# A change to a kernel

A Trainium2 kernel in Tile. Each change is traced through the code before it is run; then its result is given, and at the end why.

## The inputs

From the reference program:

~~~python
kernel_name = 'mk_sandwich_d1_jaxref_r8_cf1b76'
~~~

The reference program's inputs, by name, type and shape:

~~~text
L0_attn_x: float32 [16, 256, 256]
L0_attn_W_Q: float32 [16, 256, 128]
L0_attn_W_K: float32 [16, 256, 128]
L0_attn_W_V: float32 [16, 256, 128]
L0_attn_W_O: float32 [16, 128, 256]
L0_attn_b_Q: float32 [16, 128]
L0_attn_b_K: float32 [16, 128]
L0_attn_b_V: float32 [16, 128]
L0_attn_b_O: float32 [256]
L0_ffn_gate_W_packed: int32 [2048, 128]
L0_ffn_gate_scales: float32 [2048, 8]
L0_ffn_up_W_packed: int32 [2048, 128]
L0_ffn_up_scales: float32 [2048, 8]
L0_ffn_down_W_packed: int32 [256, 1024]
L0_ffn_down_scales: float32 [256, 64]
~~~

## The kernel

This version passes the check below.

~~~python
import math
from collections import deque
from contextlib import ExitStack
import concourse.bass as bass
import concourse.tile as tile
from concourse import mybir
from concourse._compat import with_exitstack
from concourse.masks import make_identity
F32 = mybir.dt.float32
F32R = mybir.dt.float32r
I32 = mybir.dt.int32
AF = mybir.ActivationFunctionType
ALU = mybir.AluOpType
B, S, D, H, E, FF = 16, 256, 256, 16, 128, 2048
P = 128
NT = B * S
TB = 512
NBLK = NT // TB
NG = 8
BIG = 1.0e30
EPS = 1e-5
@with_exitstack
def kernel_body(
    ctx: ExitStack,
    tc: tile.TileContext,
    x: bass.AP,
    wq: bass.AP,
    wk: bass.AP,
    wv: bass.AP,
    wo: bass.AP,
    bq: bass.AP,
    bk: bass.AP,
    bv: bass.AP,
    bo: bass.AP,
    gp: bass.AP,
    gs: bass.AP,
    up: bass.AP,
    us: bass.AP,
    dp: bass.AP,
    ds: bass.AP,
    out: bass.AP,
):
    nc = tc.nc
    qscale = -1.0 / math.sqrt(E)
    const = ctx.enter_context(tc.tile_pool(name="const", bufs=1))
    res = ctx.enter_context(tc.tile_pool(name="res", bufs=1))
    wp = ctx.enter_context(tc.tile_pool(name="w", bufs=2))
    work = ctx.enter_context(tc.tile_pool(name="work", bufs=2))
    small = ctx.enter_context(tc.tile_pool(name="small", bufs=4))
    dram = ctx.enter_context(tc.tile_pool(name="dram", bufs=1, space=bass.MemoryType.DRAM))
    ps = ctx.enter_context(tc.tile_pool(name="ps", bufs=1, space=bass.MemoryType.PSUM))
    def f(ap):
        return ap.bitcast(F32)
    ident = const.tile([P, P], F32, name="ident")
    make_identity(nc, ident)
    mask = const.tile([P, 2 * P], F32, name="mask")
    nc.gpsimd.memset(mask, 0.0)
    nc.gpsimd.affine_select(
        out=mask[:, P:], in_=mask[:, P:], pattern=[[-1, P]],
        compare_op=ALU.is_ge, fill=BIG, base=0, channel_multiplier=1,
    )
    mhalf = const.tile([P, 4], F32, name="mhalf")
    nc.gpsimd.memset(mhalf, -0.5)
    bqk = const.tile([P, 3, H], F32, name="bqk")
    nc.sync.dma_start(bqk[:, 0, :], bq)
    nc.sync.dma_start(bqk[:, 1, :], bk)
    nc.sync.dma_start(bqk[:, 2, :], bv)
    bqs = const.tile([P, H], F32, name="bqs")
    nc.vector.tensor_scalar_mul(bqs, bqk[:, 0, :], qscale)
    bob = const.tile([P, D], F32, name="bob")
    nc.sync.dma_start(bob, bo.unsqueeze(0).to_broadcast([P, D]))
    x1d = dram.tile([NT, D], F32, name="x1d")
    xT = {}
    xT2 = set()
    acc = {}
    urgent, idle = deque(), deque()
    turn = [0]
    def step(jobs):
        while jobs:
            try:
                next(jobs[0])
                return
            except StopIteration:
                jobs.popleft()
    def tick(every=2):
        turn[0] += 1
        step(urgent)
        if turn[0] % every == 0:
            step(idle)
    def finish(jobs):
        while jobs:
            step(jobs)
    def half(t, b, hf):
        r = b * TB + hf * S
        return t[r : r + S, :].rearrange("(t p) d -> p t d", p=P)
    def ln_stats(src):
        n = src.shape[1]
        st = small.tile([P, 2, 6], F32, tag="st", name="st")
        mv = small.tile([P, 2, 2], F32, tag="mv", name="mv")
        rs = small.tile([P, 2], F32, tag="rs", name="rs")
        for t in range(n):
            nc.vector.bn_stats(st[:, t, :], src[:, t, :])
        for t in range(n):
            nc.vector.bn_aggr(mv[:, t, :], st[:, t, :])
        nc.gpsimd.tensor_scalar(rs[:, :n], mv[:, :n, 1], EPS, 1.0, ALU.add, ALU.mult)
        nc.gpsimd.tensor_tensor(rs[:, :n], rs[:, :n], mhalf[:, :n], ALU.pow)
        return mv, rs
    def ln_apply(dst, src, mv, rs, strided=False):
        for t in range(src.shape[1]):
            i = src[:, t, :]
            o = dst[:, t, :]
            if strided:
                i = i.rearrange("p (h two) -> p two h", two=2)
                o = o.rearrange("p (two h) -> p two h", two=2)
            nc.vector.tensor_scalar(
                o, i, mv[:, t, 0:1], rs[:, t : t + 1], ALU.subtract, ALU.mult
            )
    def to_xT(b, hf, xn):
        tp = ps.tile([P, 2, S], F32, tag="tpa", name="tpx")
        for kt in range(2):
            for t in range(2):
                nc.tensor.transpose(
                    tp[:, kt, t * P : (t + 1) * P], xn[:, t, kt * P : (kt + 1) * P], ident
                )
        if hf == 0:
            xT[b] = res.tile([P, 2, 2, TB], F32R, tag=f"xT{b}", name=f"xT{b}")
        cols = slice(hf * S, (hf + 1) * S)
        hi, lo = xT[b][:, 0, :, cols], xT[b][:, 1, :, cols]
        nc.scalar.copy(hi, tp)
        nc.vector.tensor_tensor(lo, tp, f(hi), ALU.subtract)
    def ln1(b):
        for hf in range(2):
            xs = work.tile([P, 2, D], F32, tag="xs", name="xs", bufs=3)
            nc.sync.dma_start(xs, half(x, b, hf))
            mv, rs = ln_stats(xs)
            yield
            yield
            xn = work.tile([P, 2, D], F32, tag="xn", name="xn")
            ln_apply(xn, xs, mv, rs)
            yield
            to_xT(b, hf, xn)
            yield
    W = {}
    RAW = {}
    def w_load(g, n):
        src = {"q": wq, "k": wk, "v": wv, "o": wo}[n]
        raw = work.tile([P, 512], F32, tag="raw", name=f"raw{n}", bufs=4)
        nc.sync.dma_start(raw, src[g])
        RAW[g, n] = raw
    def w_split(g, n):
        raw = RAW.pop((g, n))
        w = wp.tile([P, 2, 512], F32R, tag=f"w{n}", name=f"w{n}", bufs=2)
        c = qscale if n == "q" else 1.0
        nc.scalar.activation(w[:, 0], raw, AF.Copy, scale=c)
        nc.vector.scalar_tensor_tensor(w[:, 1], raw, c, f(w[:, 0]), ALU.mult, ALU.subtract)
        W[n, g] = w.rearrange("p s (k c) -> p s k c", k=2)
    PASSES = ((0, 0), (0, 1), (1, 0))
    def mm3(o, terms, start=True, stop=True):
        n = 3 * len(terms)
        i = 0
        for lhs, rhs in terms:
            for a, c in PASSES:
                nc.tensor.matmul(o, lhs(a), rhs(c), start=start and i == 0, stop=stop and i == n - 1)
                i += 1
    Q, K, V, PR, PT, Z, SC = {}, {}, {}, {}, {}, {}, {}
    def st_qk(u):
        g, b, j = u
        h = 2 * g + j
        xt = xT[b]
        cols = slice(j * E, (j + 1) * E)
        pk = ps.tile([P, TB], F32, tag="pj", name="pk", bufs=3)
        mm3(pk, [(lambda a, kt=kt: W["k", g][:, a, kt, cols], lambda c, kt=kt: xt[:, c, kt, :]) for kt in range(2)])
        kh = work.tile([P, TB], F32R, tag="kh", name="kh")
        kl = work.tile([P, TB], F32R, tag="kl", name="kl")
        kr = work.tile([P, 2, P], F32, tag="kr", name="kr")
        bias = bqk[:, 1, h : h + 1]
        nc.scalar.activation(kh, pk, AF.Identity, bias=bias)
        nc.scalar.activation(kr, pk.rearrange("p (a c) -> p a c", a=2)[:, :, 0:P], AF.Identity, bias=bias)
        nc.vector.scalar_tensor_tensor(kl, pk, bias, f(kh), ALU.add, ALU.subtract)
        K[u] = (kh, kl, kr)
        pq = ps.tile([P, TB], F32, tag="pj", name="pq", bufs=3)
        mm3(pq, [(lambda a, kt=kt: W["q", g][:, a, kt, cols], lambda c, kt=kt: xt[:, c, kt, :]) for kt in range(2)])
        qh = work.tile([P, 2, P], F32R, tag="qh", name="qh")
        ql = work.tile([P, 2, P], F32R, tag="ql", name="ql")
        qr = work.tile([P, 2, P], F32, tag="qr", name="qr")
        bias = bqs[:, h : h + 1]
        pq2 = pq.rearrange("p (a c) -> p a c", a=2)
        nc.scalar.activation(qh, pq2[:, :, P:], AF.Identity, bias=bias)
        nc.scalar.activation(qr, pq2[:, :, 0:P], AF.Identity, bias=bias)
        nc.vector.scalar_tensor_tensor(ql, pq2[:, :, P:], bias, f(qh), ALU.add, ALU.subtract)
        Q[u] = (qh, ql, qr)
    def st_v(g, b, hf):
        xt = xT[b]
        pv = ps.tile([P, 2, 2 * E], F32, tag="pj", name="pv", bufs=3)
        for bi in range(2):
            tok = slice(bi * S + hf * P, bi * S + hf * P + P)
            mm3(pv[:, bi, :], [(lambda a, kt=kt: xt[:, a, kt, tok], lambda c, kt=kt: W["v", g][:, c, kt, :]) for kt in range(2)])
        if hf == 0:
            vh = work.tile([P, 2, 2 * E], F32R, tag="vh", name="vh")
            vl = work.tile([P, 2, 2 * E], F32R, tag="vl", name="vl")
            nc.scalar.copy(vh, pv)
            nc.vector.tensor_tensor(vl, pv, f(vh), ALU.subtract)
            V[g, b] = [vh, vl, None]
        else:
            vr = work.tile([P, 2, 2 * E], F32, tag="vr", name="vr")
            nc.vector.tensor_copy(vr, pv)
            V[g, b][2] = vr
    def st_s(u):
        qh, ql, qr = Q.pop(u)
        kh, kl, kr = K.pop(u)
        pr = work.tile([P, 2, 3, P], F32, tag="pr", name="pr")
        mn = small.tile([P, 2, 2], F32, tag="mn", name="mn")
        sm = small.tile([P, 2, 2], F32, tag="sm", name="sm")
        rc = small.tile([P, 2, 2], F32, tag="rc", name="rc")
        for bi in range(2):
            sc = ps.tile([P, 3 * P], F32, tag="sc", name="sc", bufs=2)
            ks = slice(bi * S, (bi + 1) * S)
            nc.tensor.matmul(sc[:, 0:P], qr[:, bi, :], kr[:, bi, :], start=True, stop=True)
            mm3(sc[:, P:], [(lambda a: (qh, ql)[a][:, bi, :], lambda c: (kh, kl)[c][:, ks])])
            for q, cs in ((0, slice(0, P)), (1, slice(P, 3 * P))):
                nc.vector.tensor_tensor_reduce(
                    sc[:, cs], sc[:, cs], mask[:, 2 * P - (cs.stop - cs.start) :], scale=1.0, scalar=3.0e38,
                    op0=ALU.add, op1=ALU.min, accum_out=mn[:, bi, q : q + 1],
                )
            prf = pr[:, bi].rearrange("p a c -> p (a c)")
            for q, cs in ((0, slice(0, P)), (1, slice(P, 3 * P))):
                nc.scalar.activation(
                    prf[:, cs], sc[:, cs], AF.Exp, bias=mn[:, bi, q : q + 1], scale=-1.0,
                    accum_out=sm[:, bi, q : q + 1],
                )
            nc.vector.reciprocal(rc[:, bi, :], sm[:, bi, :])
            for q, cs in ((0, slice(0, P)), (1, slice(P, 3 * P))):
                nc.gpsimd.tensor_scalar(
                    prf[:, cs], prf[:, cs], rc[:, bi, q : q + 1], 1.0, ALU.mult, ALU.mult
                )
        PR[u] = pr
    def st_t(u):
        pr = PR.pop(u)
        ta = ps.tile([P, 2, S], F32, tag="tpa", name="ta")
        tb = ps.tile([P, 2, P], F32, tag="tpb", name="tb")
        for bi in range(2):
            for c in range(2):
                nc.tensor.transpose(ta[:, bi, c * P : (c + 1) * P], pr[:, bi, c, :], ident)
        for bi in range(2):
            nc.tensor.transpose(tb[:, bi, :], pr[:, bi, 2, :], ident)
        ph = work.tile([P, 2, S], F32R, tag="ph", name="ph")
        pl = work.tile([P, 2, S], F32R, tag="pl", name="pl")
        pt = work.tile([P, 2, P], F32, tag="pt", name="pt")
        nc.scalar.copy(ph, ta)
        nc.vector.tensor_tensor(pl, ta, f(ph), ALU.subtract)
        nc.scalar.copy(pt, tb)
        PT[u] = (ph, pl, pt)
    def st_z(u):
        g, b, j = u
        ph, pl, pt = PT.pop(u)
        vh, vl, vr = V[g, b]
        e = slice(j * E, (j + 1) * E)
        pz = ps.tile([P, TB], F32, tag="pz", name="pz")
        for bi in range(2):
            o = pz[:, bi * S : (bi + 1) * S]
            mm3(o, [(lambda a: (vh, vl)[a][:, bi, e], lambda c: (ph, pl)[c][:, bi, :])], stop=False)
            nc.tensor.matmul(o[:, P:], vr[:, bi, e], pt[:, bi, :], start=False, stop=True)
        zh = work.tile([P, TB], F32R, tag="zh", name="zh", bufs=3)
        zl = work.tile([P, TB], F32R, tag="zl", name="zl", bufs=3)
        bias = bqk[:, 2, 2 * g + j : 2 * g + j + 1]
        nc.scalar.activation(zh, pz, AF.Identity, bias=bias)
        nc.vector.scalar_tensor_tensor(zl, pz, bias, f(zh), ALU.add, ALU.subtract)
        Z[u] = (zh, zl)
    def st_o(g, b, half):
        z = [Z[g, b, j] for j in range(2)]
        po = ps.tile([P, 2, D], F32, tag="pj", name="po", bufs=3)
        for t in range(2):
            tok = slice((2 * half + t) * P, (2 * half + t + 1) * P)
            mm3(po[:, t, :], [(lambda a, j=j: z[j][a][:, tok], lambda c, j=j: W["o", g][:, c, j, :]) for j in range(2)])
        if half == 0 and g == 0:
            acc[b] = res.tile([P, 4, D], F32, tag=f"acc{b}", name=f"acc{b}")
        a = acc[b][:, 2 * half : 2 * half + 2, :]
        nc.vector.tensor_tensor(a, po, bob.unsqueeze(1).to_broadcast([P, 2, D]) if g == 0 else a, ALU.add)
        if half == 1:
            for j in range(2):
                del Z[g, b, j]
            if g == NG - 1:
                urgent.append(mid(b))
    def mid(b):
        for hf in range(2):
            a = acc[b][:, 2 * hf : 2 * hf + 2, :]
            xs = work.tile([P, 2, D], F32, tag="xs", name="xs", bufs=3)
            nc.sync.dma_start(xs, half(x, b, hf))
            mv, rs = ln_stats(a)
            yield
            yield
            ln_apply(a, a, mv, rs)
            nc.gpsimd.tensor_tensor(xs, xs, a, ALU.add)
            nc.sync.dma_start(half(x1d, b, hf), xs)
            yield
            yield
            mv, rs = ln_stats(xs)
            yield
            yield
            xn = work.tile([P, 2, D], F32, tag="xn", name="xn")
            ln_apply(xn, xs, mv, rs, strided=True)
            yield
            to_xT(b, hf, xn)
            yield
        xT2.add(b)
    FW = {}
    FSRC = {"g": (gp, gs, "wq", 2), "u": (up, us, "wk", 2), "d": (dp, ds, "wo", 2)}
    def f_prep(g, n):
        psrc, ssrc, tag, bufs = FSRC[n]
        c = work.tile([P, 2, 256], I32, tag="raw", name="codes", bufs=4)
        pk = work.tile([P, 256], I32, tag="raw", name="packed", bufs=4)
        sc = work.tile([P, 256], F32, tag="vh", name="scales")
        nc.sync.dma_start(pk, psrc[g])
        nc.sync.dma_start(sc, ssrc[g].unsqueeze(1).to_broadcast([8, 16, 256]))
        nc.vector.tensor_scalar(c[:, 0, :], pk, 15, None, ALU.bitwise_and)
        nc.vector.tensor_scalar(c[:, 1, :], pk, 4, 15, ALU.arith_shift_right, ALU.bitwise_and)
        yield
        sg = work.tile([P, 2, 256], F32, tag="vl", name="sg")
        nc.vector.tensor_scalar(sg, c, 8.0, -2.0, ALU.is_ge, ALU.mult)
        nc.vector.tensor_scalar(c, c, 7, None, ALU.bitwise_and)
        yield
        v = work.tile([P, 2, 256], F32, tag="vr", name="v")
        t = work.tile([P, 2, 256], F32, tag="raw", name="t", bufs=4)
        nc.vector.tensor_scalar(t, c, 4.0, 0.5, ALU.max, ALU.mult)
        nc.vector.scalar_tensor_tensor(v, c, 0.5, t, ALU.mult, ALU.add)
        yield
        nc.vector.tensor_scalar(t, c, 6.0, 8.0, ALU.max, ALU.subtract)
        nc.gpsimd.tensor_tensor(v, v, t, ALU.add)
        yield
        nc.vector.scalar_tensor_tensor(v, sg, 1.0, v, ALU.add, ALU.mult)
        nc.gpsimd.tensor_tensor(v, v, sc.unsqueeze(1).to_broadcast([P, 2, 256]), ALU.mult)
        yield
        w = wp.tile([P, 2, 2, 256], F32R, tag=tag, name=f"w{n}", bufs=bufs)
        nc.scalar.copy(w[:, 0], v)
        yield
        nc.gpsimd.tensor_tensor(w[:, 1], v, f(w[:, 0]), ALU.subtract)
        FW[n, g] = w
        yield
    I = {}
    def st_gu(g, b, c):
        xt = xT[b]
        cols = slice(c * P, (c + 1) * P)
        pg = ps.tile([P, TB], F32, tag="pj", name="pg", bufs=3)
        mm3(pg, [(lambda a, kt=kt: FW["g", g][:, a, kt, cols], lambda s, kt=kt: xt[:, s, kt, :]) for kt in range(2)])
        pu = ps.tile([P, TB], F32, tag="sc", name="pu", bufs=2)
        mm3(pu, [(lambda a, kt=kt: FW["u", g][:, a, kt, cols], lambda s, kt=kt: xt[:, s, kt, :]) for kt in range(2)])
        ge = work.tile([P, TB], F32, tag="kh", name="ge")
        nc.scalar.activation(ge, pg, AF.Gelu_apprx_tanh)
        it = work.tile([P, TB], F32, tag="kl", name="it")
        nc.vector.tensor_tensor(it, pu, ge, ALU.mult)
        th, tl, bufs = (("zh", "zl", 3), ("ph", "pl", 2))[c]
        ih = work.tile([P, TB], F32R, tag=th, name="ih", bufs=bufs)
        il = work.tile([P, TB], F32R, tag=tl, name="il", bufs=bufs)
        nc.scalar.copy(ih, it)
        nc.vector.tensor_tensor(il, it, f(ih), ALU.subtract)
        I[g, b, c] = (ih, il)
    def st_d(g, b, half):
        i = [I[g, b, c] for c in range(2)]
        po = ps.tile([P, 2, D], F32, tag=("tpb", "pz")[half], name="pd")
        for t in range(2):
            tok = slice((2 * half + t) * P, (2 * half + t + 1) * P)
            mm3(po[:, t, :], [(lambda a, c=c: i[c][a][:, tok], lambda s, c=c: FW["d", g][:, s, c, :]) for c in range(2)])
        if half == 0 and g == 0:
            acc[b] = res.tile([P, 4, D], F32, tag=f"acc{b}", name=f"facc{b}")
        a = acc[b][:, 2 * half : 2 * half + 2, :]
        if g == 0:
            nc.vector.tensor_copy(a, po)
        else:
            nc.vector.tensor_tensor(a, po, a, ALU.add)
        if half == 1 and g == NG - 1:
            urgent.append(end(b))
    def end(b):
        for hf in range(2):
            a = acc[b][:, 2 * hf : 2 * hf + 2, :]
            xs = work.tile([P, 2, D], F32, tag="xs", name="x1", bufs=3)
            nc.sync.dma_start(xs, half(x1d, b, hf))
            mv, rs = ln_stats(a)
            yield
            yield
            ln_apply(a, a, mv, rs)
            nc.gpsimd.tensor_tensor(xs, xs, a, ALU.add)
            nc.sync.dma_start(half(out, b, hf), xs)
            yield
    units = [(g, b, j) for g in range(NG) for b in range(NBLK) for j in range(2)]
    N = len(units)
    pairs = [(g, b) for g in range(NG) for b in range(NBLK)]
    def split(g, n):
        w_split(g, n)
        yield
    for n in "kqvo":
        w_load(0, n)
    urgent.append(ln1(0))
    finish(urgent)
    for n in "kqvo":
        w_split(0, n)
    urgent.append(ln1(1))
    for i in range(-2, N + 1):
        p = i // 2
        if i % 2 == 0 and 0 <= p < len(pairs):
            g, b = pairs[p]
            if g == 0 and b + 2 < NBLK:
                urgent.append(ln1(b + 2))
            if g + 1 < NG:
                if b == 0:
                    for n in "kqvo":
                        w_load(g + 1, n)
                if 2 <= b < 6:
                    idle.append(split(g + 1, "kqvo"[b - 2]))
            elif b < 3:
                idle.append(f_prep(0, "gud"[b]))
        if i + 1 >= 0 and i + 1 < N:
            st_s(units[i + 1])
            tick()
        odd = i % 2 == 1
        fills = [None, None]
        if not odd and p - 1 >= 0:
            fills = [lambda hf=hf: st_o(*pairs[p - 1], hf) for hf in range(2)]
        if odd and p + 1 < len(pairs):
            fills = [lambda hf=hf: st_v(*pairs[p + 1], hf) for hf in range(2)]
        if fills[0]:
            fills[0]()
            tick()
        if 0 <= i < N:
            st_z(units[i])
            tick()
        if i + 2 < N:
            st_qk(units[i + 2])
            tick()
            tick()
        if fills[1]:
            fills[1]()
            tick()
        if i + 1 >= 0 and i + 1 < N:
            st_t(units[i + 1])
            tick()
    finish(idle)
    for i in range(len(pairs) + 1):
        if i < len(pairs):
            g, b = pairs[i]
            if b == 0:
                finish(idle)
            if g + 1 < NG and b < 3:
                idle.append(f_prep(g + 1, "gud"[b]))
            while b not in xT2:
                step(urgent)
            st_gu(g, b, 0)
            tick(1)
        if i > 0:
            st_d(*pairs[i - 1], 0)
            tick(1)
        if i < len(pairs):
            st_gu(g, b, 1)
            tick(1)
        if i > 0:
            st_d(*pairs[i - 1], 1)
            tick(1)
    finish(urgent)
_OUTS = [((NT, D), "float32")]
def kernel(**inputs):
    import numpy as np
    import concourse.bacc as bacc
    from concourse.bass_utils import run_bass_kernel_spmd
    a = {n.removeprefix("L0_"): np.asarray(v) for n, v in inputs.items()}
    def heads(w):
        return w.reshape(NG, 2, 2, P, E).transpose(0, 3, 2, 1, 4).reshape(NG, P, 512)
    def rows(w):
        return w.reshape(NG, P, 2, P).transpose(0, 3, 2, 1).reshape(NG, P, 256)
    def row_scales(s):
        return s.reshape(NG, P, 2, 8).transpose(0, 3, 2, 1).reshape(NG, 8, 256)
    laid = {
        "x": a["attn_x"].reshape(NT, D),
        "wq": heads(a["attn_W_Q"]),
        "wk": heads(a["attn_W_K"]),
        "wv": heads(a["attn_W_V"]),
        "wo": a["attn_W_O"].reshape(NG, 2, E, D).transpose(0, 2, 1, 3).reshape(NG, P, 512),
        "bq": a["attn_b_Q"].T,
        "bk": a["attn_b_K"].T,
        "bv": a["attn_b_V"].T,
        "bo": a["attn_b_O"],
        "gp": rows(a["ffn_gate_W_packed"]),
        "gs": row_scales(a["ffn_gate_scales"]),
        "up": rows(a["ffn_up_W_packed"]),
        "us": row_scales(a["ffn_up_scales"]),
        "dp": a["ffn_down_W_packed"].reshape(D, NG, P).transpose(1, 2, 0),
        "ds": a["ffn_down_scales"].reshape(D, NG, 8).transpose(1, 2, 0),
    }
    nc = bacc.Bacc("TRN2", target_bir_lowering=False, num_devices=1)
    arrays, args = {}, []
    for name, v in laid.items():
        v = np.ascontiguousarray(v)
        arrays[f"in_{name}"] = v
        args.append(nc.dram_tensor(f"in_{name}", v.shape, mybir.dt.from_np(v.dtype), kind="ExternalInput").ap())
    for i, (shape, dtype) in enumerate(_OUTS):
        dt = mybir.dt.from_np(np.dtype(dtype))
        args.append(nc.dram_tensor(f"out_{i}", shape, dt, kind="ExternalOutput").ap())
    with tile.TileContext(nc) as tc:
        kernel_body(tc, *args)
    r = run_bass_kernel_spmd(nc, [arrays], core_ids=[0])
    return r.results[0]["out_0"].reshape(B, S, D)
~~~

## The check

Each version is built for the chip and then run in the instruction-level simulator with its race detector on. The run must end, and the outputs must be finite and agree with the reference within bounds. A version can fail by a data race, a semaphore race, a deadlock, NaN or inf, wrong values, a read of memory that it has not written, or a refusal by the build. The simulator fills memory that was never written with NaN and refuses most reads of bytes that still belong to an earlier tile. Tile gives a tile its slot at its first write; tiles of one tag take their slots in the order in which the code first writes them, while other ready work may be reordered; a deadlock over slots is found when the kernel is built.

## Change 1, to the kernel above

~~~diff
--- before.py
+++ after.py
@@ -46,7 +46,7 @@
     res = ctx.enter_context(tc.tile_pool(name="res", bufs=1))
     wp = ctx.enter_context(tc.tile_pool(name="w", bufs=2))
     work = ctx.enter_context(tc.tile_pool(name="work", bufs=2))
-    small = ctx.enter_context(tc.tile_pool(name="small", bufs=4))
+    small = ctx.enter_context(tc.tile_pool(name="small", bufs=3))
     dram = ctx.enter_context(tc.tile_pool(name="dram", bufs=1, space=bass.MemoryType.DRAM))
     ps = ctx.enter_context(tc.tile_pool(name="ps", bufs=1, space=bass.MemoryType.PSUM))
     def f(ap):
@@ -62,13 +62,8 @@
     mhalf = const.tile([P, 4], F32, name="mhalf")
     nc.gpsimd.memset(mhalf, -0.5)
     bqk = const.tile([P, 3, H], F32, name="bqk")
-    nc.sync.dma_start(bqk[:, 0, :], bq)
-    nc.sync.dma_start(bqk[:, 1, :], bk)
-    nc.sync.dma_start(bqk[:, 2, :], bv)
     bqs = const.tile([P, H], F32, name="bqs")
-    nc.vector.tensor_scalar_mul(bqs, bqk[:, 0, :], qscale)
     bob = const.tile([P, D], F32, name="bob")
-    nc.sync.dma_start(bob, bo.unsqueeze(0).to_broadcast([P, D]))
     x1d = dram.tile([NT, D], F32, name="x1d")
     xT = {}
     xT2 = set()
@@ -93,30 +88,30 @@
     def half(t, b, hf):
         r = b * TB + hf * S
         return t[r : r + S, :].rearrange("(t p) d -> p t d", p=P)
-    def ln_stats(src):
-        n = src.shape[1]
-        st = small.tile([P, 2, 6], F32, tag="st", name="st")
-        mv = small.tile([P, 2, 2], F32, tag="mv", name="mv")
-        rs = small.tile([P, 2], F32, tag="rs", name="rs")
+    def ln_stats(srcs):
+        n = len(srcs)
+        st = small.tile([P, 4, 6], F32, tag="st", name="st")
+        mv = small.tile([P, 4, 2], F32, tag="mv", name="mv")
+        rs = small.tile([P, 4], F32, tag="rs", name="rs")
         for t in range(n):
-            nc.vector.bn_stats(st[:, t, :], src[:, t, :])
+            nc.vector.bn_stats(st[:, t, :], srcs[t])
         for t in range(n):
             nc.vector.bn_aggr(mv[:, t, :], st[:, t, :])
         nc.gpsimd.tensor_scalar(rs[:, :n], mv[:, :n, 1], EPS, 1.0, ALU.add, ALU.mult)
         nc.gpsimd.tensor_tensor(rs[:, :n], rs[:, :n], mhalf[:, :n], ALU.pow)
         return mv, rs
-    def ln_apply(dst, src, mv, rs, strided=False):
-        for t in range(src.shape[1]):
-            i = src[:, t, :]
-            o = dst[:, t, :]
-            if strided:
-                i = i.rearrange("p (h two) -> p two h", two=2)
-                o = o.rearrange("p (two h) -> p two h", two=2)
-            nc.vector.tensor_scalar(
-                o, i, mv[:, t, 0:1], rs[:, t : t + 1], ALU.subtract, ALU.mult
-            )
+    def pairs_of_h(ap, out):
+        return ap.rearrange("p (two h) -> p two h" if out else "p (h two) -> p two h", two=2)
+    def ln_apply(dst, src, mv, rs, t):
+        nc.vector.tensor_scalar(dst, src, mv[:, t, 0:1], rs[:, t : t + 1], ALU.subtract, ALU.mult)
+    def ln_shift(mv, rs, n):
+        nb = small.tile([P, 4], F32, tag="nb", name="nb")
+        nc.vector.scalar_tensor_tensor(nb[:, :n], mv[:, :n, 0], -1.0, rs[:, :n], ALU.mult, ALU.mult)
+        return nb
+    def ln_apply_act(dst, src, nb, rs, t):
+        nc.scalar.activation(dst, src, AF.Identity, bias=nb[:, t : t + 1], scale=rs[:, t : t + 1])
     def to_xT(b, hf, xn):
-        tp = ps.tile([P, 2, S], F32, tag="tpa", name="tpx")
+        tp = ps.tile([P, 2, S], F32, tag="tpb", name="tpx")
         for kt in range(2):
             for t in range(2):
                 nc.tensor.transpose(
@@ -128,15 +123,24 @@
         hi, lo = xT[b][:, 0, :, cols], xT[b][:, 1, :, cols]
         nc.scalar.copy(hi, tp)
         nc.vector.tensor_tensor(lo, tp, f(hi), ALU.subtract)
+    def x_load(src, b, hf):
+        xs = work.tile([P, 2, D], F32, tag="xs", name="xs", bufs=4)
+        nc.sync.dma_start(xs, half(src, b, hf))
+        return xs
     def ln1(b):
+        xs = [x_load(x, b, hf) for hf in range(2)]
+        yield
+        yield
+        yield
+        mv, rs = ln_stats([xs[hf][:, t, :] for hf in range(2) for t in range(2)])
+        yield
+        yield
+        yield
         for hf in range(2):
-            xs = work.tile([P, 2, D], F32, tag="xs", name="xs", bufs=3)
-            nc.sync.dma_start(xs, half(x, b, hf))
-            mv, rs = ln_stats(xs)
-            yield
-            yield
             xn = work.tile([P, 2, D], F32, tag="xn", name="xn")
-            ln_apply(xn, xs, mv, rs)
+            for t in range(2):
+                ln_apply(xn[:, t, :], xs[hf][:, t, :], mv, rs, 2 * hf + t)
+            yield
             yield
             to_xT(b, hf, xn)
             yield
@@ -203,7 +207,7 @@
             V[g, b] = [vh, vl, None]
         else:
             vr = work.tile([P, 2, 2 * E], F32, tag="vr", name="vr")
-            nc.vector.tensor_copy(vr, pv)
+            nc.scalar.copy(vr, pv)
             V[g, b][2] = vr
     def st_s(u):
         qh, ql, qr = Q.pop(u)
@@ -282,57 +286,75 @@
             if g == NG - 1:
                 urgent.append(mid(b))
     def mid(b):
+        a = [acc[b][:, t, :] for t in range(4)]
+        xs = [x_load(x, b, hf) for hf in range(2)]
+        xt = [xs[t // 2][:, t % 2, :] for t in range(4)]
+        mv, rs = ln_stats(a)
+        yield
+        yield
+        yield
+        nb = ln_shift(mv, rs, 4)
         for hf in range(2):
-            a = acc[b][:, 2 * hf : 2 * hf + 2, :]
-            xs = work.tile([P, 2, D], F32, tag="xs", name="xs", bufs=3)
-            nc.sync.dma_start(xs, half(x, b, hf))
-            mv, rs = ln_stats(a)
-            yield
-            yield
-            ln_apply(a, a, mv, rs)
-            nc.gpsimd.tensor_tensor(xs, xs, a, ALU.add)
-            nc.sync.dma_start(half(x1d, b, hf), xs)
-            yield
-            yield
-            mv, rs = ln_stats(xs)
-            yield
-            yield
+            for t in range(2 * hf, 2 * hf + 2):
+                ln_apply_act(a[t], a[t], nb, rs, t)
+            yield
+            nc.gpsimd.tensor_tensor(xs[hf], xs[hf], acc[b][:, 2 * hf : 2 * hf + 2, :], ALU.add)
+            nc.sync.dma_start(half(x1d, b, hf), xs[hf])
+            yield
+        yield
+        mv, rs = ln_stats(xt)
+        yield
+        yield
+        yield
+        nb = ln_shift(mv, rs, 4)
+        for hf in range(2):
             xn = work.tile([P, 2, D], F32, tag="xn", name="xn")
-            ln_apply(xn, xs, mv, rs, strided=True)
+            for t in range(2):
+                ln_apply_act(
+                    pairs_of_h(xn[:, t, :], True), pairs_of_h(xt[2 * hf + t], False), nb, rs, 2 * hf + t
+                )
+            yield
             yield
             to_xT(b, hf, xn)
             yield
         xT2.add(b)
     FW = {}
-    FSRC = {"g": (gp, gs, "wq", 2), "u": (up, us, "wk", 2), "d": (dp, ds, "wo", 2)}
-    def f_prep(g, n):
-        psrc, ssrc, tag, bufs = FSRC[n]
-        c = work.tile([P, 2, 256], I32, tag="raw", name="codes", bufs=4)
-        pk = work.tile([P, 256], I32, tag="raw", name="packed", bufs=4)
-        sc = work.tile([P, 256], F32, tag="vh", name="scales")
+    FV = {}
+    FSRC = {"g": (gp, gs, "wq"), "u": (up, us, "wk"), "d": (dp, ds, "wo")}
+    def f_decode(g, n):
+        psrc, ssrc, _ = FSRC[n]
+        tags = ("xn", "xs", "xs", "xs") if g == 0 else ("pr", "vh", "vl", "vr")
+        bufs = 4 if g == 0 else 2
+        ld = work.tile([P, 2, 256], F32, tag=tags[0], name="ld")
+        pk, sc = ld[:, 0, :].bitcast(I32), ld[:, 1, :]
         nc.sync.dma_start(pk, psrc[g])
         nc.sync.dma_start(sc, ssrc[g].unsqueeze(1).to_broadcast([8, 16, 256]))
+        yield
+        yield
+        c = work.tile([P, 2, 256], I32, tag=tags[1], name="codes", bufs=bufs)
+        sg = work.tile([P, 2, 256], F32, tag=tags[2], name="sg", bufs=bufs)
+        t = work.tile([P, 2, 256], F32, tag=tags[3], name="t", bufs=bufs)
+        v = work.tile([P, 2, 256], F32, tag="raw", name="v", bufs=4)
         nc.vector.tensor_scalar(c[:, 0, :], pk, 15, None, ALU.bitwise_and)
         nc.vector.tensor_scalar(c[:, 1, :], pk, 4, 15, ALU.arith_shift_right, ALU.bitwise_and)
-        yield
-        sg = work.tile([P, 2, 256], F32, tag="vl", name="sg")
         nc.vector.tensor_scalar(sg, c, 8.0, -2.0, ALU.is_ge, ALU.mult)
+        yield
         nc.vector.tensor_scalar(c, c, 7, None, ALU.bitwise_and)
-        yield
-        v = work.tile([P, 2, 256], F32, tag="vr", name="v")
-        t = work.tile([P, 2, 256], F32, tag="raw", name="t", bufs=4)
         nc.vector.tensor_scalar(t, c, 4.0, 0.5, ALU.max, ALU.mult)
+        yield
         nc.vector.scalar_tensor_tensor(v, c, 0.5, t, ALU.mult, ALU.add)
-        yield
         nc.vector.tensor_scalar(t, c, 6.0, 8.0, ALU.max, ALU.subtract)
         nc.gpsimd.tensor_tensor(v, v, t, ALU.add)
         yield
+        yield
         nc.vector.scalar_tensor_tensor(v, sg, 1.0, v, ALU.add, ALU.mult)
         nc.gpsimd.tensor_tensor(v, v, sc.unsqueeze(1).to_broadcast([P, 2, 256]), ALU.mult)
-        yield
-        w = wp.tile([P, 2, 2, 256], F32R, tag=tag, name=f"w{n}", bufs=bufs)
+        FV[n, g] = v
+        yield
+    def f_split(g, n):
+        v = FV.pop((n, g))
+        w = wp.tile([P, 2, 2, 256], F32R, tag=FSRC[n][2], name=f"w{n}", bufs=2)
         nc.scalar.copy(w[:, 0], v)
-        yield
         nc.gpsimd.tensor_tensor(w[:, 1], v, f(w[:, 0]), ALU.subtract)
         FW[n, g] = w
         yield
@@ -354,42 +376,59 @@
         nc.scalar.copy(ih, it)
         nc.vector.tensor_tensor(il, it, f(ih), ALU.subtract)
         I[g, b, c] = (ih, il)
+    PD = deque(["tpb", "pz", "tpa"])
     def st_d(g, b, half):
         i = [I[g, b, c] for c in range(2)]
-        po = ps.tile([P, 2, D], F32, tag=("tpb", "pz")[half], name="pd")
-        for t in range(2):
-            tok = slice((2 * half + t) * P, (2 * half + t + 1) * P)
-            mm3(po[:, t, :], [(lambda a, c=c: i[c][a][:, tok], lambda s, c=c: FW["d", g][:, s, c, :]) for c in range(2)])
+        last = g == NG - 1
+        PD.rotate(-1)
+        po = ps.tile([P, 2, D], F32, tag=PD[0], name="pd")
         if half == 0 and g == 0:
             acc[b] = res.tile([P, 4, D], F32, tag=f"acc{b}", name=f"facc{b}")
-        a = acc[b][:, 2 * half : 2 * half + 2, :]
-        if g == 0:
-            nc.vector.tensor_copy(a, po)
-        else:
-            nc.vector.tensor_tensor(a, po, a, ALU.add)
-        if half == 1 and g == NG - 1:
-            urgent.append(end(b))
-    def end(b):
-        for hf in range(2):
-            a = acc[b][:, 2 * hf : 2 * hf + 2, :]
-            xs = work.tile([P, 2, D], F32, tag="xs", name="x1", bufs=3)
-            nc.sync.dma_start(xs, half(x1d, b, hf))
-            mv, rs = ln_stats(a)
-            yield
-            yield
-            ln_apply(a, a, mv, rs)
-            nc.gpsimd.tensor_tensor(xs, xs, a, ALU.add)
-            nc.sync.dma_start(half(out, b, hf), xs)
-            yield
+        each = 1 if last and b == NBLK - 1 else 2
+        for t in range(2):
+            n = 2 * half + t
+            tok = slice(n * P, (n + 1) * P)
+            mm3(po[:, t, :], [(lambda a, c=c: i[c][a][:, tok], lambda s, c=c: FW["d", g][:, s, c, :]) for c in range(2)])
+            if (t + 1) % each == 0:
+                a = acc[b][:, n + 1 - each : n + 1, :]
+                p = po[:, t + 1 - each : t + 1, :]
+                if g == 0:
+                    nc.vector.tensor_copy(a, p)
+                else:
+                    nc.vector.tensor_tensor(a, p, a, ALU.add)
+                if last:
+                    urgent.append(end(b, n + 1 - each, each))
+    def end(b, first, n):
+        r = b * TB + first * P
+        rows = [y[r : r + n * P, :].rearrange("(t p) d -> p t d", p=P) for y in (x1d, out)]
+        a = acc[b][:, first : first + n, :]
+        xs = work.tile([P, 2, D], F32, tag="xs", name="x1", bufs=4)[:, :n, :]
+        nc.sync.dma_start(xs, rows[0])
+        mv, rs = ln_stats([a[:, t, :] for t in range(n)])
+        yield
+        yield
+        nb = ln_shift(mv, rs, n)
+        for t in range(n):
+            ln_apply_act(a[:, t, :], a[:, t, :], nb, rs, t)
+        (nc.vector if b == NBLK - 1 else nc.gpsimd).tensor_tensor(xs, xs, a, ALU.add)
+        nc.sync.dma_start(rows[1], xs)
+        yield
     units = [(g, b, j) for g in range(NG) for b in range(NBLK) for j in range(2)]
     N = len(units)
     pairs = [(g, b) for g in range(NG) for b in range(NBLK)]
     def split(g, n):
         w_split(g, n)
         yield
+    first = ln1(0)
+    next(first)
     for n in "kqvo":
         w_load(0, n)
-    urgent.append(ln1(0))
+    nc.sync.dma_start(bqk[:, 0, :], bq)
+    nc.sync.dma_start(bqk[:, 1, :], bk)
+    nc.sync.dma_start(bqk[:, 2, :], bv)
+    nc.vector.tensor_scalar_mul(bqs, bqk[:, 0, :], qscale)
+    nc.sync.dma_start(bob, bo.unsqueeze(0).to_broadcast([P, D]))
+    urgent.append(first)
     finish(urgent)
     for n in "kqvo":
         w_split(0, n)
@@ -404,10 +443,12 @@
                 if b == 0:
                     for n in "kqvo":
                         w_load(g + 1, n)
-                if 2 <= b < 6:
-                    idle.append(split(g + 1, "kqvo"[b - 2]))
+                if 1 <= b < 3:
+                    idle.extend(split(g + 1, n) for n in ("kq", "vo")[b - 1])
+                if g == NG - 2 and 3 <= b < 6:
+                    idle.append(f_decode(0, "gud"[b - 3]))
             elif b < 3:
-                idle.append(f_prep(0, "gud"[b]))
+                idle.append(f_split(0, "gud"[b]))
         if i + 1 >= 0 and i + 1 < N:
             st_s(units[i + 1])
             tick()
@@ -435,24 +476,24 @@
             tick()
     finish(idle)
     for i in range(len(pairs) + 1):
-        if i < len(pairs):
+        now = i < len(pairs)
+        stages = []
+        if now:
             g, b = pairs[i]
             if b == 0:
                 finish(idle)
             if g + 1 < NG and b < 3:
-                idle.append(f_prep(g + 1, "gud"[b]))
+                idle.append(f_decode(g + 1, "gud"[b]))
+                idle.append(f_split(g + 1, "gud"[b]))
             while b not in xT2:
                 step(urgent)
-            st_gu(g, b, 0)
-            tick(1)
+            stages.extend((st_gu, (g, b, c)) for c in range(2))
         if i > 0:
-            st_d(*pairs[i - 1], 0)
-            tick(1)
-        if i < len(pairs):
-            st_gu(g, b, 1)
-            tick(1)
-        if i > 0:
-            st_d(*pairs[i - 1], 1)
+            stages.extend((st_d, (*pairs[i - 1], hf)) for hf in range(2))
+        if 0 < i < len(pairs) - 1:
+            stages = [stages[n] for n in (0, 2, 1, 3)]
+        for st, args in stages:
+            st(*args)
             tick(1)
     finish(urgent)
 _OUTS = [((NT, D), "float32")]
~~~

### Trace

1. The hunks, in order.
- Pool `small` goes from 4 slots per tag to 3.
- The writes of `bqk`, `bqs` and `bob` leave the top of the kernel.
- `ln_stats` takes up to 4 tiles; `st`, `mv`, `rs` widen; new are `ln_shift` (tag `nb`) and `ln_apply_act` on ScalarE; `tp` moves from `tpa` to `tpb`.
- `x_load` (tag `xs`, 4 slots); `ln1` loads both halves first and has more yields.
- The `vr` copy moves to ScalarE.
- `mid` works on 4 tiles; `f_prep` becomes `f_decode` and `f_split`, with tags `xn`/`xs` for g=0, `pr`/`vh`/`vl`/`vr` otherwise, and `v` in `raw`.
- `st_d` rotates over `tpb`, `pz`, `tpa`; `end` takes a row range.
- Prologue: the first step of `ln1(0)`, weight loads, bias loads.
- Weight splits at b=1,2; `f_decode(0)` at g=6, b=3..5; `f_split(0)` at g=7, b<3.
- FFN loop: a list of stages.

2. Bias loads. The writes of `bqk`, `bqs` and `bob` come before `finish(urgent)` in the prologue. Their first readers are `st_qk(units[0])` at i=-2 and `st_o` at i=2. Writer precedes reader for all three.

3. PSUM. The tags are `tpa` 1, `tpb` 1, `pj` 3, `sc` 2, `pz` 1: 8 banks. `tp` is [128,2,256] fp32, 2048 bytes, one bank. `tp`, `tb` and `pd` are each written and read inside one function with no yield, so each frees its slot before the next tile of the tag is traced. ScalarE may read PSUM, so `nc.scalar.copy(vr, pv)` is legal.

4. Steps of the new `ln1`. One `tick()` makes one `next()` on the head of `urgent`.
- Step 1: both `x_load`; steps 2, 3 empty.
- Step 4: `ln_stats`; steps 5, 6 empty.
- Step 7: `ln_apply` for hf=0; step 8 empty.
- Step 9: `to_xT(b, 0, xn)` creates `xT[b]` and writes columns 0:256.
- Step 10: `ln_apply` for hf=1; step 11 empty.
- Step 12: `to_xT(b, 1, xn)` writes columns 256:512.

The old version needed 8 steps. `ln1(0)` is drained by `finish(urgent)`, so `xT[0]` is whole. `ln1(1)` is appended just before the loop and advances only by ticks. Does it reach step 12 before the first reader of `xT[1]`?

5. Ticks of the attention loop.
- i=-2: p=-1, no `st_s`, no fills, no `st_z`; `st_qk(units[0])` gives ticks 1, 2.
- i=-1: odd; `st_s` tick 3, `st_v` tick 4, `st_qk(units[1])` ticks 5, 6, `st_v` tick 7, `st_t` tick 8.
- i=0: `ln1(2)` is queued behind; `st_s` tick 9; no fills as p-1=-1; `st_z(units[0])` tick 10; then `st_qk(units[2])`.

`units[2]` is (0,1,0). After 10 ticks `ln1(1)` has run step 10. `xT[1]` exists since step 9, so the lookup `xt = xT[b]` succeeds. The matmuls take `xt[:, c, kt, :]`, all 512 columns, for both `pk` and `pq`. Columns 256:512 are written at step 12, the second tick after this `st_qk`. The attention loop has no guard like the FFN loop's `while b not in xT2`. Tile derives dependencies from the traced order, so it records the read first and the write of those columns after it. The matmul reads bytes that this tile has not written, on every schedule.

6. What follows the read. Tag `xT1` has had no earlier tile, so those bytes are unwritten. If the read itself is let through, they hold NaN: columns 256:512 of `pk` and `pq` become NaN, then `kh`, `kr`, `qr` for bi=1, the scores, `acc[1]` and output rows 768..1023. The unwritten read comes first in that chain.

7. Later blocks. i=0 ends at tick 13, whose step pops `ln1(1)` and runs step 1 of `ln1(2)`; its step 12 falls on tick 24. i=1 gives ticks 14..20, and i=2 gives 21..23 before `st_qk(units[4])` reads `xT[2]`. That is one tick short: the same fault again. `ln1(3)` runs ticks 25..36 and its reader comes after tick 37, in time. From there each pair gives 14 ticks for 12 steps.

8. Weight slots. `split(g+1)` of k and q at b=1 takes the slot of `W[.., g-1]`, last read by `st_qk` of (g-1,7,1) in the previous group. The split of o at b=2 follows `st_o(g-1,7)`, traced in pair (g,0). At g=7, `f_split(0,"g")` replaces `W["q",6]` and `f_split(0,"d")` at b=2 replaces `W["o",6]`, both finished. In the FFN, `f_split(g+1,"d")` is queued at b=2, after `st_d(g-1,7)` at b=0.

9. Tag `raw`. At g=6 the four loads of b=0 are consumed by the splits at b=1,2, which stand ahead of `f_decode(0)` in `idle`. The three `v` tiles then hold 3 of 4 slots until g=7, where `w_load` does not run. No tile needs a fifth slot.

10. `f_decode(0)` in `xs` and `xn`. It has 7 steps, and `idle` gets 7 per pair, so the three jobs end within group 6, before `mid(0)` at g=7. Each holds `c`, `sg`, `t` in 3 of 4 `xs` slots, and the jobs run one after another. `ld[:,0]` and `ld[:,1]` are both written by DMA before the first read. `v` is first written by `scalar_tensor_tensor(v, c, 0.5, t, ...)`, after `t`. The arithmetic is in the old order. In the FFN a group needs 3 × 8 = 24 idle steps of 32 ticks, with `finish(idle)` at b=0 behind them.

11. `mid` and `end`. `urgent` runs one job at a time, so at most two `xs` tiles and two each of `mv`, `rs`, `nb` are live against 4 and 3 slots. `ln_apply_act` computes `rs*x + (-mean*rs)`, which is the normalisation. For n=1 or 2, only `[:, :n]` of `mv`, `rs`, `nb` is written and read. For b=7, g=7, `end(7, n, 1)` covers rows 3584 + 128n for n=0..3; otherwise `first` is 0 and 2 with n=2. All rows of `out` are stored.

12. FFN stage order. At i=63 the order is gu0, gu1, d0, d1; `I[7,7,1]` takes the second `ph`/`pl` slot while `I[7,6,1]` holds the first, and `zh` has 3 slots. SBUF grows by one `xs` slot of 2048 bytes and a few hundred bytes of `small`.

13. Weighing. The slot, bank and operand checks close. The fault of step 5 is fixed by the traced order and is met at the third `st_qk`; step 7 repeats it. The forecast is a failure on the read of the unwritten half of `xT[1]`, with NaN as the form it would take if the read were not refused.

Verdict before the run: it reads memory that it has not written, or goes out of bounds (chance of passing: 3 in 100).

### Result

The version read memory that it had not written, or went out of bounds.

~~~text
RuntimeError: Attempt to read data for sbuf tensor xT1_341 (id: 64) accessed memory that's partially uninitialized
~~~

## Trying a fix

Step 5 found it: the message's `xT1` is block 1's tile, read half written by `st_qk(units[2])`. Step 7 gives the repeat on `xT[2]`. A repair must finish both halves before any reader; a guard does so whatever the tick count, and keeps the new `ln1`.

~~~diff
--- before.py
+++ after.py
@@ -67,4 +67,5 @@
     x1d = dram.tile([NT, D], F32, name="x1d")
     xT = {}
+    xT1 = set()
     xT2 = set()
     acc = {}
@@ -124,4 +125,6 @@
         nc.scalar.copy(hi, tp)
         nc.vector.tensor_tensor(lo, tp, f(hi), ALU.subtract)
+        if hf == 1:
+            xT1.add(b)
     def x_load(src, b, hf):
         xs = work.tile([P, 2, D], F32, tag="xs", name="xs", bufs=4)
@@ -466,4 +469,6 @@
             tick()
         if i + 2 < N:
+            while units[i + 2][1] not in xT1:
+                step(urgent)
             st_qk(units[i + 2])
             tick()
~~~

At i=0 the guard runs steps 11 and 12 of `ln1(1)` before `st_qk(units[2])`. `ln1(2)` then reaches step 12 before `st_qk(units[4])`, and `st_v` always follows its block's first `st_qk`. No tile or slot is added, and `tpb` is still used within one function at a time. An awaited job is always queued, so the loop ends. The remaining risk is a later fault in the decode or `mid` stages, hidden by the early stop. Chance of passing: 90 in 100.

The patched version passed the check.

The pass confirms that the guard closes the read of step 5, and that nothing in the decode, `mid` or FFN parts fails the check; the patched version was not run on a chip. It cures the fault: at i=0 the guard traces steps 11 and 12 of `ln1(1)` before `st_qk(units[2])`. It gives up the tick spacing of those two steps and no part of the change. No other place needs mending.

## Why change 1 failed

The rule comes from the code: dependencies follow traced order, so the write must be traced before the read. In the original kernel only the count protected these lines: 8 steps were done within 10 ticks.

A chip would be harmed (not run): by the code, K and Q for rows 768..1023 in head 0, unit (0,1,0), would come from bytes read before `to_xT` writes them.

The trace in hindsight. The forecast was right. Steps 4 and 5 decided it, and both hold on recount. Three smaller statements are false, and none bears on the forecast. Step 2 overlooks the first reader of `bqk`, which is `nc.vector.tensor_scalar_mul(bqs, bqk[:, 0, :], qscale)` in the prologue; it is traced after the load that it needs. Step 10 gives every FFN group 32 ticks, but group 0 has 30, because i=0 runs only two stages; that is still enough for 24 steps. Step 12 has `small` growing by a few hundred bytes, but before padding it goes from 4 × 120 = 480 to 3 × 208 = 624 bytes per partition, 144 more. The result settles the doubt of step 6: the read is refused before any NaN appears. The second fault, of step 7, recounts correctly. The patched version does not have it: with steps 11 and 12 of `ln1(1)` done early, `ln1(2)` finishes before its reader, and the same guard covers every block. The bank check of step 3 and the slot checks of steps 8 to 12 concern lines that the patched version keeps. The SBUF fit in step 12 was left unsummed; the build accepted it.

To carry over. When a change adds yields to a generator that is advanced by ticks, count its steps against the ticks before the first reader of what it writes, for each of the first blocks, or guard the reader so that the count does not matter. A tile created at the first half's write passes the name lookup while its second half is still unwritten.
